# Multi-head attention followed by routed experts over 32 batches

A Trainium2 kernel in raw Bass, and a series of changes to it. Each change is traced through the code, then its result is given.

Each of the 32 batches is normalised, projected to queries, keys and values, attended over 16 heads and passed to four gated experts, with five engines running their own instruction streams. `over_batches` overlaps neighbouring batches: in one step an engine may prepare batch n + 1, attend batch n, finish the attention output of n - 1 and run the experts of n - 2. PE multiplies and transposes into the PSUM tensors `sc`, `up_a`, `up_b`, `pv` and `misc`, which ScalarE and DVE evacuate, while Pool does SBUF arithmetic and sync issues the DMAs. Queries and keys go through a DRAM scratch into two parities of `q_stack` and `k_stack`, which are blanked once at the start. Order between engines comes only from hand-counted semaphores.

## The inputs

The reference program's inputs, by name, type and shape:

~~~text
L0_attn_x: float32 [32, 256, 128]
L0_attn_w_qkv: float32 [384, 128]
L0_attn_w_out: float32 [128, 128]
L0_attn_b_out: float32 [128]
L0_ffn_router_w: float32 [128, 4]
L0_ffn_router_b: float32 [4]
L0_ffn_w1: float32 [4, 128, 512]
L0_ffn_w3: float32 [4, 128, 512]
L0_ffn_w2: float32 [4, 512, 128]
~~~

## The kernel

This version passes the check below. Parts that the changes do not touch are left out, as marked.

~~~python
import concourse.bass as bass
from concourse import mybir
from contextlib import ExitStack
def attention_then_experts_kernel(nc: bass.Bass, x: bass.AP, w_qkv: bass.AP, w_out: bass.AP, b_out: bass.AP,
                                  router_w: bass.AP, router_b: bass.AP, w1: bass.AP, w3: bass.AP, w2: bass.AP,
                                  out: bass.AP):
    F32 = mybir.dt.float32
    F32R = mybir.dt.float32r
    ALU = mybir.AluOpType
    ACT = mybir.ActivationFunctionType
    AX = mybir.AxisListType
    B, S, D = x.shape
    E, _, F = w1.shape
    H = 16
    HD = D // H
    SCALE = float(HD) ** -0.5
    EPS = 1e-5
    C = S // 128
    G = H // 4
    FB = F // 128
    NB = E * FB
    U = G * C
    MROW = 96
    KROWS = MROW + 2
    UP = NB // 2
    scratch = nc.dram_tensor("qk_scratch", [4, 128, S], F32).ap()
    def row_to_all(ap, n):
        return bass.AP(ap.tensor, ap.offset, [[0, 128], [1, n]])
    ctx = ExitStack()
    with ctx:
        def sb(name, shape, dt=F32):
            return ctx.enter_context(nc.sbuf_tensor(name, shape, dt))
        def sem(name):
            return ctx.enter_context(nc.semaphore(name))
        ident = sb("ident", [128, 128])
        proj_T = sb("proj_T", [128, 4, D])
        w1_hi = sb("w1_hi", [128, E, F], F32R)
        w1_lo = sb("w1_lo", [128, E, F], F32R)
        w3_hi = sb("w3_hi", [128, E, F], F32R)
        w3_lo = sb("w3_lo", [128, E, F], F32R)
        w2_sb = sb("w2_sb", [128, NB, D])
        rw_raw = sb("rw_raw", [128, E])
        rw_hi = sb("rw_hi", [128, E], F32R)
        rw_lo = sb("rw_lo", [128, E], F32R)
        b_out_all = sb("b_out_all", [128, D])
        router_b_all = sb("router_b_all", [128, E])
        earlier = sb("earlier", [128, E, E])
        x_in = sb("x_in", [128, C, D])
        xn = sb("xn", [128, C, D])
        xn_T = sb("xn_T", [128, S])
        qk = sb("qk", [128, 2 * S])
        qk_split = sb("qk_split", [128, 2, 2 * S], F32R)
        q_stack = [sb(f"q_stack{i}", [128, H, S], F32R) for i in range(2)]
        k_stack = [sb(f"k_stack{i}", [128, H, S], F32R) for i in range(2)]
        v_pad = [sb(f"v_pad{i}", [128, C, H, 32]) for i in range(2)]
        mx = sb("mx", [128, C, H])
        m_split = sb("m_split", [H // 2, 2, S], F32R)
        w_sq = sb("w_sq", [128, 2, 4 * S])
        poly = sb("poly", [128, U, 4 * S])
        o_T = sb("o_T", [128, G, S])
        den_r = sb("den_r", [128, C, H])
# ... lines 62 to 96 left out
        sc = ctx.enter_context(nc.psum_tensor("sc", [128, 2, 4 * S], F32))
        up_a = ctx.enter_context(nc.psum_tensor("up_a", [128, 2 * S], F32))
        up_b = ctx.enter_context(nc.psum_tensor("up_b", [128, 2 * S], F32))
        pv = ctx.enter_context(nc.psum_tensor("pv", [128, 2, S], F32))
        misc = ctx.enter_context(nc.psum_tensor("misc", [128, 512], F32))
        ld_proj = sem("ld_proj")
        ld_bias = sem("ld_bias")
        ld_experts = sem("ld_experts")
        ident_ok = sem("ident_ok")
        consts_ok = sem("consts_ok")
        consts_v = sem("consts_v")
        blank = [sem(f"blank{i}") for i in range(2)]
        split_ok = sem("split_ok")
        wT_full = sem("wT_full")
        proj_ok = sem("proj_ok")
        x_loaded = sem("x_loaded")
        xr_loaded = sem("xr_loaded")
        xres_ok = sem("xres_ok")
        agg_ok = sem("agg_ok")
# ... lines 116 to 172 left out
        RANK = 2 + E.bit_length() - 1
        GATE = 4
        def no(i, off):
            return 2 * i + off
        def has(i, off):
            return not isinstance(i, int) or 0 <= no(i, off) < B
        def after(eng, s, count):
            if not isinstance(count, int) or count > 0:
                eng.wait_ge(s, count)
        def pair_count(i, off, each):
            return (i + off // 2 + 1) * each
        def over_batches(eng, half_a, half_b):
            for n in range(-2, 4):
                half_a(n // 2, n % 2)
                half_b(n // 2, n % 2)
            with eng.Fori(2, B // 2 - 1) as i:
                for off in range(2):
                    half_a(i, off)
                    half_b(i, off)
            for n in range(B - 2, B + 2):
                half_a(n // 2, n % 2)
                half_b(n // 2, n % 2)
        def blank_stacks(eng, par):
            eng.memset(q_stack[par][0:MROW].bitcast(F32), 0.0).then_inc(blank[par], 1)
            eng.memset(k_stack[par][0:MROW].bitcast(F32), 0.0).then_inc(blank[par], 1)
            eng.wait_ge(blank[par], 2)
            eng.memset(k_stack[par][MROW:KROWS].bitcast(F32), 1.0).then_inc(blank[par], 1)
            eng.wait_ge(blank[par], 3)
        block = ctx.enter_context(nc.Block())
        @block.sync
        def _(sp):
            sp.dma_start(poly[:, 4, 0:3 * D].rearrange("p (s d) -> p s d", s=3),
                         w_qkv.rearrange("(s o) d -> o s d", s=3)).then_inc(ld_proj, 16)
            sp.dma_start(poly[:, 4, 3 * D:4 * D], w_out).then_inc(ld_proj, 16)
            def other_weights():
                sp.dma_start(b_out_all[:], row_to_all(b_out, D)).then_inc(ld_bias, 16)
                sp.dma_start(router_b_all[:], row_to_all(router_b, E)).then_inc(ld_bias, 16)
                sp.dma_start(rw_raw[:], router_w).then_inc(ld_bias, 16)
                sp.dma_start(poly[:, 0:2, :].rearrange("p a (b f) -> p (a b) f", b=2),
                             w1.rearrange("e d f -> d e f")).then_inc(ld_experts, 16)
                sp.dma_start(poly[:, 2:4, :].rearrange("p a (b f) -> p (a b) f", b=2),
                             w3.rearrange("e d f -> d e f")).then_inc(ld_experts, 16)
                sp.dma_start(w2_sb[:], w2.rearrange("e (c p) d -> p (e c) d", p=128)).then_inc(ld_experts, 16)
            def value(v):
                if not isinstance(v, int):
                    sp.compute_val(v)
                return v
            def address(offset):
                value(offset)
                value(offset * 4)
                return offset
            def batch_at(t, offset):
                return bass.AP(t.tensor, offset, [[D, 128], [128 * D, C], [1, D]])
            def first_half(i, off):
                n = no(i, off)
                par = (off + 1) % 2
                xn_used, x_from, y_from = value(n + 2), address((n + 2) * S * D), address(n * S * D)
                split, scratch_read, w_used = value(n + 2), value(pair_count(i, off, 128)), value(U * n)
                stored_qk, res_used = value(16 * (n + 2)), value(n)
                if has(i, off + 2):
                    after(sp, xn_ok, xn_used)
                    sp.dma_start(x_in[:], batch_at(x, x_from)).then_inc(x_loaded, 16)
                if isinstance(i, int) and n == -2:
                    other_weights()
                if has(i, off + 1):
                    after(sp, qk_ok, split)
                    after(sp, stacked[1 - par], scratch_read)
                    sp.dma_start(scratch.rearrange("a p t -> p a t"),
                                 qk_split[:].rearrange("p a t -> p (a t)").rearrange(
                                     "p (a t) -> p a t", t=S).bitcast(F32)).then_inc(qk_stored, 16)
                    after(sp, w_full, w_used)
                    sp.wait_ge(qk_stored, stored_qk)
                    if isinstance(i, int) and 0 <= n + 1 < 2:
                        sp.wait_ge(blank[par], 3)
                    for stack, parts in ((q_stack, (0, 0, 2, 2)), (k_stack, (1, 3, 1, 3))):
                        for r, part in enumerate(parts):
                            sp.dma_start(stack[par][HD * r:HD * (r + 1), :, :].bitcast(F32),
                                         scratch[part].rearrange("(h d) t -> d h t", d=HD)).then_inc(stacked[par], 16)
                if has(i, off):
                    after(sp, xres_ok, res_used)
                    sp.dma_start(x_res[:], batch_at(x, y_from)).then_inc(xr_loaded, 16)
            def second_half(i, off):
                n = no(i, off)
                m_split_at, added, out_at = [value(2 * (n + 1) + h + 1) for h in range(2)], value(E * C * (n - 1)), address((n - 2) * S * D)
                if has(i, off + 1):
                    par = (off + 1) % 2
                    for h in range(2):
                        heads = slice(h * H // 2, (h + 1) * H // 2)
                        sp.wait_ge(m_ok, m_split_at[h])
                        for a in range(2):
                            sp.dma_start(q_stack[par][MROW + a:MROW + a + 1, heads, :].bitcast(F32),
                                         m_split[:, a, :].bitcast(F32)).then_inc(m_stacked[h][par], 16)
                if has(i, off - 2):
                    par = off % 2
                    sp.wait_ge(acc_ok, added)
                    sp.dma_start(batch_at(out, out_at), y_acc[par][:]).then_inc(stored[par], 16)
            over_batches(sp, first_half, second_half)
            for par in range(2):
                sp.wait_ge(stored[par], 16 * (B // 2))
        @block.gpsimd
        def _(pool):
# ... lines 274 to 278 left out
            nc.gpsimd.memset(three_halves[:], 1.5).then_inc(consts_ok, 1)
            pool.wait_ge(consts_ok, 3)
            nc.gpsimd.affine_select(out=ident[:], in_=ident[:], compare_op=ALU.not_equal, fill=1.0, base=0,
                                    pattern=[[-1, 128]], channel_multiplier=1).then_inc(ident_ok, 1)
            nc.gpsimd.affine_select(out=earlier[:], in_=earlier[:], compare_op=ALU.is_ge, fill=0.0, base=-1,
                                    pattern=[[1, E], [-1, E]], channel_multiplier=0).then_inc(consts_ok, 1)
            pool.wait_ge(consts_ok, 4)
            def first_half(i, off):
                if has(i, off + 1):
                    m = no(i, off) + 1
                    pool.wait_ge(qk_out, m + 1)
                    after(pool, qk_stored, 16 * m)
                    nc.gpsimd.tensor_tensor(qk_split[:, 0, :], qk[:], zero[:].to_broadcast([128, 2 * S]), ALU.add).then_inc(qk_hi_ok, 1)
                    pool.wait_ge(qk_hi_ok, m + 1)
                    nc.gpsimd.tensor_tensor(qk_split[:, 1, :], qk[:], qk_split[:, 0, :].bitcast(F32),
                                            ALU.subtract).then_inc(qk_ok, 1)
                if isinstance(i, int) and no(i, off) == -1:
                    blank_stacks(pool, 1)
                if isinstance(i, int) and no(i, off) == 0:
                    pool.wait_ge(ld_bias, 16 * 3)
                if has(i, off):
                    m = no(i, off)
                    pool.wait_ge(xr_loaded, 16 * (m + 1))
                    after(pool, y_ok, C * m)
                    for c in range(C):
                        last = nc.gpsimd.tensor_tensor(x_resb[:, c, :], x_res[:, c, :], b_out_all[:], ALU.add)
                    last.then_inc(xres_ok, 1)
            def second_half(i, off):
                lo, hi = (0 if has(i, off - 1) else C), (2 * C if has(i, off + 2) else C)
                if lo < hi:
                    n = no(i, off)
                    k = n + 2
                    s = slice(lo, hi)
                    pool.wait_ge(agg_ok, k + 1)
                    nc.gpsimd.tensor_tensor(var_eps[:, s], mean_var[:, s, 1], eps_all[:, s], ALU.add).then_inc(var_ok, 1)
                    pool.wait_ge(var_ok, k + 1)
                    nc.gpsimd.tensor_tensor(half_var[:, s], var_eps[:, s], minus_half[:, s],
                                            ALU.mult).then_inc(newton_step, 1)
                    pool.wait_ge(rstd0_ok, k + 1)
                    nc.gpsimd.tensor_tensor(newton[:, s], rstd0[:, s], rstd0[:, s], ALU.mult).then_inc(newton_step, 1)
                    pool.wait_ge(newton_step, 4 * k + 2)
                    nc.gpsimd.tensor_tensor(newton[:, s], newton[:, s], half_var[:, s], ALU.mult).then_inc(newton_step, 1)
                    pool.wait_ge(newton_step, 4 * k + 3)
                    nc.gpsimd.tensor_tensor(newton[:, s], newton[:, s], three_halves[:, s],
                                            ALU.add).then_inc(newton_step, 1)
                    pool.wait_ge(newton_step, 4 * k + 4)
                    if has(i, off - 1):
                        after(pool, xn2T_full, n - 1)
                    if has(i, off + 2):
                        after(pool, xnT_full, n + 2)
                    nc.gpsimd.tensor_tensor(rstd[:, s], rstd0[:, s], newton[:, s], ALU.mult).then_inc(rstd_ok, 1)
                    nc.gpsimd.drain()
                    for t in range(lo, hi):
                        dst, src = ((xn2[:, t, :], y_acc[(off - 1) % 2][:, t, :]) if t < C
                                    else (xn[:, t - C, :], x_in[:, t - C, :]))
                        ins = nc.gpsimd.tensor_scalar(dst, src, mean_var[:, t, 0:1], rstd[:, t:t + 1], ALU.subtract,
                                                      ALU.mult)
                        if t == C - 1:
                            ins.then_inc(xn2_ok, 1)
                        if t == 2 * C - 1:
                            ins.then_inc(xn_ok, 1)
                if has(i, off - 1):
                    m = no(i, off) - 1
                    pool.wait_ge(xn2_out, m + 1)
                    after(pool, b_full, UP * m)
                    after(pool, lg_full, m)
                    nc.gpsimd.tensor_tensor(xn2_hi[:], xn2_T[:], zero[:].to_broadcast([128, S]), ALU.add).then_inc(xn2_hi_ok, 1)
                    pool.wait_ge(xn2_hi_ok, m + 1)
                    nc.gpsimd.tensor_tensor(xn2_lo[:], xn2_T[:], xn2_hi[:].bitcast(F32),
                                            ALU.subtract).then_inc(xn2_lo_ok, 1)
                    m = no(i, off) - 1
                    pool.wait_ge(compared, m + 1)
                    for c in range(C):
                        last = nc.gpsimd.tensor_tensor(equal[:, c], equal[:, c], earlier[:], ALU.mult)
                    last.then_inc(rank_step, 1)
                    pool.wait_ge(rank_step, RANK * m + 1)
                    nc.gpsimd.tensor_tensor(above[:].rearrange("p c i j -> p (c i j)"),
                                            above[:].rearrange("p c i j -> p (c i j)"),
                                            equal[:].rearrange("p c i j -> p (c i j)"),
                                            ALU.add).then_inc(rank_step, 1)
                    j, step = E // 2, 2
                    while j:
                        pool.wait_ge(rank_step, RANK * m + step)
                        dst = above[:, :, :, 0:j] if j > 1 else rank[:].unsqueeze(3)
                        nc.gpsimd.tensor_tensor(dst, above[:, :, :, 0:j], above[:, :, :, j:2 * j],
                                                ALU.add).then_inc(rank_step, 1)
                        j, step = j // 2, step + 1
            over_batches(pool, first_half, second_half)
        @block.scalar
        def _(act):
            def first_half(i, off):
                n = no(i, off)
                act.preload_act_table_set("silu_and_others")
                def square(u):
                    k = U * n + u
                    act.wait_ge(w_full, k + 1)
                    after(act, poly_ok, k - 1 if u > 1 else k - u)
                    nc.scalar.activation(w_sq[:, u % 2, :], sc[:, u % 2, :], ACT.Square).then_inc(sq_ok, 1)
                for u in range(U):
                    if 1 < u < U - 1 and has(i, off):
                        square(u)
                    if u == 2 and has(i, off + 1):
                        m, par = n + 1, (off + 1) % 2
                        act.wait_ge(v_full, m + 1)
                        act.wait_ge(consts_v, 4)
                        after(act, pv_full, G * (m - 1))
                        for c in range(C):
                            last = nc.scalar.copy(v_pad[par][:, c, :, 0:HD],
                                                  pv[:, 0, c * D:(c + 1) * D].rearrange("p (h d) -> p h d", d=HD))
                        last.then_inc(v_ok, 1)
                    if u == 5 and has(i, off - 1):
                        m = n - 1
                        act.wait_ge(attnT_full, m + 1)
                        after(act, res_full, m)
                        nc.scalar.copy(attn_T[:], misc[:, 0:S]).then_inc(attnT_ok, 1)
                    if has(i, off - 2):
                        k = UP * (n - 2) + u
                        act.wait_ge(a_full, k + 1)
                        after(act, hid_ok, k - 1 if u > 1 else k - u)
                        nc.scalar.activation(silu_a[:, u % 2, :], up_a[:], ACT.Silu).then_inc(silu_ok, 1)
                    if u == U - 1 and has(i, off):
                        square(u)
                    if u == 0 and has(i, off):
                        square(0)
                        square(1)
                    if u == 0 and has(i, off + 1):
                        m = n + 1
                        act.wait_ge(qk_full, m + 1)
                        after(act, qk_ok, m)
                        nc.scalar.copy(qk[:], misc[:]).then_inc(qk_out, 1)
            def second_half(i, off):
                n = no(i, off)
                act.preload_act_table_set("natural_log_exp_and_others")
                def log_of(g):
                    act.wait_ge(poly_ok, U * n + C * (g + 1))
                    nc.scalar.activation(poly[:, C * g:C * (g + 1), :], poly[:, C * g:C * (g + 1), :], ACT.Ln,
                                         bias=two[:]).then_inc(ln_ok, 1)
                def weights_of(g):
                    act.wait_ge(ln_ok, G * n + g + 1)
                    nc.scalar.activation(poly[:, C * g:C * (g + 1), :], poly[:, C * g:C * (g + 1), :], ACT.Exp,
                                         scale=-1.0).then_inc(p_ok, 1)
                if has(i, off):
                    log_of(0)
                if has(i, off):
                    log_of(1)
                lo, hi = (0 if has(i, off - 1) else C), (2 * C if has(i, off + 2) else C)
                if lo < hi:
                    k = n + 2
                    s = slice(lo, hi)
                    act.wait_ge(var_ok, k + 1)
                    nc.scalar.activation(ln_var[:, s], var_eps[:, s], ACT.Ln).then_inc(lnv_ok, 1)
                    act.wait_ge(lnv_ok, k + 1)
                    after(act, rstd_ok, k)
                    nc.scalar.activation(rstd0[:, s], ln_var[:, s], ACT.Exp, scale=-0.5).then_inc(rstd0_ok, 1)
                for g in range(G):
                    if has(i, off):
                        if 0 < g < G - 1:
                            log_of(g + 1)
                        weights_of(g)
                    if g == 1 and has(i, off - 1):
                        m = n - 1
                        act.wait_ge(xn2T_full, m + 1)
                        after(act, xn2_lo_ok, m)
                        nc.scalar.copy(xn2_T[:], misc[:, 0:S]).then_inc(xn2_out, 1)
                if has(i, off - 1):
                    m = n - 1
                    act.wait_ge(shift_ok, m + 1)
                    after(act, gates_ok, GATE * m)
                    nc.scalar.activation(exp_l[:], shifted[:], ACT.Exp).then_inc(exp_ok, 1)
            act.wait_ge(consts_v, 4)
            over_batches(act, first_half, second_half)
        @block.vector
        def _(dve):
            nc.vector.memset(two[:], 2.0).then_inc(consts_v, 1)
            for par in range(2):
                nc.vector.memset(v_pad[par][:], 0.0)
# ... lines 455 to 458 left out
            dve.wait_ge(wT_full, 1)
            by_part = misc[:].rearrange("p (s d) -> p s d", s=4)
            for part, factor in ((0, 1.0), (1, -SCALE), (2, 1.0), (3, 1.0)):
                nc.vector.tensor_scalar(proj_T[:, part, :], by_part[:, part, :], factor, None,
                                        ALU.mult).then_inc(proj_ok, 1)
            def split_weights(k, hi, lo, raw):
                nc.vector.tensor_copy(hi, raw).then_inc(split_ok, 1)
                dve.wait_ge(split_ok, 2 * k + 1)
                nc.vector.tensor_tensor(lo, raw, hi.bitcast(F32), ALU.subtract).then_inc(split_ok, 1)
            def split_w1():
                dve.wait_ge(ld_experts, 16 * 3)
                split_weights(0, w1_hi[:].rearrange("p e f -> p (e f)"), w1_lo[:].rearrange("p e f -> p (e f)"),
                              poly[:, 0:2, :].rearrange("p a n -> p (a n)"))
            def split_w3_and_router():
                split_weights(1, w3_hi[:].rearrange("p e f -> p (e f)"), w3_lo[:].rearrange("p e f -> p (e f)"),
                              poly[:, 2:4, :].rearrange("p a n -> p (a n)"))
                dve.wait_ge(ld_bias, 16 * 3)
                split_weights(2, rw_hi[:], rw_lo[:], rw_raw[:])
            def first_half(i, off):
                n = no(i, off)
                def hidden(u):
                    k = UP * (n - 2) + u
                    dve.wait_ge(b_full, k + 1)
                    dve.wait_ge(silu_ok, k + 1)
                    if u == 0:
                        after(dve, down_full, E * (n - 2))
                    nc.vector.tensor_tensor(hid[:, 2 * u:2 * u + 2, :].rearrange("p a t -> p (a t)"),
                                            silu_a[:, u % 2, :], up_b[:], ALU.mult).then_inc(hid_ok, 1)
                def polynomial(u):
                    k = U * n + u
                    dve.wait_ge(sq_ok, k + 1)
                    if u % C == 0:
                        after(dve, pv_full, G * (n - 1) + u // C + 1)
                    nc.vector.scalar_tensor_tensor(poly[:, u, :], w_sq[:, u % 2, :], 3.0, sc[:, u % 2, :],
                                                   ALU.add, ALU.mult).then_inc(poly_ok, 1)
                def gate_step(k):
                    m, par = n - 2, off % 2
# ... lines 496 to 514 left out
                if has(i, off + 1):
                    m = n + 1
                    dve.wait_ge(xnT_full, m + 1)
                    after(dve, v_full, m)
                    nc.vector.tensor_copy(xn_T[:], misc[:, 0:S]).then_inc(xnT_ok, 1)
                if isinstance(i, int) and n == -1:
                    blank_stacks(dve, 0)
                if isinstance(i, int) and n == 0:
                    split_w3_and_router()
                for u in range(U):
                    if has(i, off - 2):
                        hidden(u)
                    if has(i, off):
                        polynomial(u)
                    if u in (1, 2, 3, 4) and has(i, off - 2):
                        gate_step(u - 1)
                    if u in (2, 3) and has(i, off - 1):
                        m, c = n - 1, u - 2
                        by_head = (misc[:] if c == 0 else pv[:].rearrange("p a t -> p (a t)")).rearrange(
                            "p (h e) -> p h e", e=32)
                        dve.wait_ge(oq_full, C * m + c + 1)
# ... lines 536 to 556 left out
            def second_half(i, off):
# ... lines 558 to 572 left out
                def scores_max(u):
                    g, c = u // C, u % C
                    dve.wait_ge(s_full, U * (n + 1) + u + 1)
                    if u == 0:
                        after(dve, mT_full, 2 * (n + 1))
                    nc.vector.tensor_reduce(mx[:, c, 4 * g:4 * g + 4],
                                            sc[:, u % 2, :].rearrange("p (j t) -> p j t", j=4), AX.X, ALU.min,
                                            negate=True).then_inc(s_used, 1)
                def add_expert(e):
                    m, par = n - 2, off % 2
                    dve.wait_ge(down_full, E * m + e + 1)
                    bank = (up_a, up_b)[e % 2]
                    for c in range(C):
                        after(dve, acc_ok, E * C * m + C * e - (C - 1) + c if e else 0)
                        nc.vector.scalar_tensor_tensor(y_acc[par][:, c, :], bank[:, c * D:(c + 1) * D],
                                                       gates[par][:, c, e:e + 1], y_acc[par][:, c, :], ALU.mult,
                                                       ALU.add).then_inc(acc_ok, 1)
                def route_logits():
                    m = n - 1
                    dve.wait_ge(lg_full, m + 1)
                    after(dve, gates_ok, GATE * m)
                    for c in range(C):
# ... lines 595 to 603 left out
                def split_maxima(h):
                    m = n + 1
                    dve.wait_ge(mT_full, 2 * m + h + 1)
                    after(dve, m_stacked[1 - h][(off + h) % 2], pair_count(i, off + h, 32))
                    nc.vector.tensor_scalar(m_split[:, 0, :], misc[0:H // 2, 0:S], 1.0, None,
                                            ALU.add).then_inc(m_hi_ok, 1)
                    dve.wait_ge(m_hi_ok, 2 * m + h + 1)
                    nc.vector.scalar_tensor_tensor(m_split[:, 1, :], misc[0:H // 2, 0:S], 1.0,
                                                   m_split[:, 0, :].bitcast(F32), ALU.add,
                                                   ALU.subtract).then_inc(m_ok, 1)
# ... lines 614 to 642 left out
        def _(pe):
# ... lines 644 to 648 left out
            pe.wait_ge(proj_ok, 4)
            def exact(dst, lhs, rhs):
                terms = ((0, 0), (0, 1), (1, 0))
                for k, (a, b) in enumerate(terms):
                    last = nc.tensor.matmul(dst, lhs[a], rhs[b], start=(k == 0), stop=(k == len(terms) - 1))
                return last
            def weighted_values(i, off, g):
                n, par = no(i, off), off % 2
                pe.wait_ge(p_ok, G * n + g + 1)
                if g == 0:
                    pe.wait_ge(v_ok, n + 2 if has(i, off + 1) else n + 1)
                    after(pe, attn_ok, C * n)
                if g == 2:
                    pe.wait_ge(o_ok0, n + 1)
                for c in range(C):
                    for j in range(4):
                        last = nc.tensor.matmul(pv[32 * j:32 * j + 32, g % 2, :], v_pad[par][:, c, 4 * g + j, :],
                                                poly[:, C * g + c, j * S:(j + 1) * S], start=(c == 0),
                                                stop=(c == C - 1))
                last.then_inc(pv_full, 1)
            def up(u, dst, hi, lo, full):
                for half in range(2):
                    e, f = divmod(2 * u + half, FB)
                    fs = slice(f * 128, (f + 1) * 128)
                    last = exact(dst[:, half * S:(half + 1) * S], (hi[:, e, fs], lo[:, e, fs]),
                                 (xn2_hi[:], xn2_lo[:]))
                last.then_inc(full, 1)
            def up_a_unit(i, off, u):
                m = no(i, off)
                after(pe, silu_ok, UP * m + u)
                if u == 0:
                    after(pe, acc_ok, E * C * m - C)
                    pe.wait_ge(xn2_lo_ok, m + 1)
                up(u, up_a, w1_hi, w1_lo, a_full)
            def up_b_unit(i, off, u):
                m = no(i, off)
                after(pe, hid_ok, UP * m + u)
                if u == 0:
                    after(pe, acc_ok, E * C * m)
                up(u, up_b, w3_hi, w3_lo, b_full)
            oq = (misc, pv[:].rearrange("p a t -> p (a t)"))
            def distances(i, off, u):
# ... lines 691 to 694 left out
                else:
                    pe.wait_ge(poly_ok, U * m + u - 1)
                if u % (U // 2) == 0:
                    pe.wait_ge(m_stacked[u // (U // 2)][par], pair_count(i, off, 32))
# ... lines 699 to 703 left out
            def first_half(i, off):
# ... lines 705 to 717 left out
                for u in range(1, U):
                    if u < U - 1 and has(i, off):
                        distances(i, off, u)
                    if u == 1 and has(i, off + 1):
                        m = n + 1
                        pe.wait_ge(xnT_ok, m + 1)
                        nc.tensor.matmul(misc[:, 0:S], proj_T[:, 0, :], xn_T[:], start=True, stop=True)
                        nc.tensor.matmul(misc[:, S:2 * S], proj_T[:, 1, :], xn_T[:], start=True,
                                         stop=True).then_inc(qk_full, 1)
                    if u == 2 and has(i, off + 1):
                        m = n + 1
                        after(pe, o_ok1, n)
                        for c in range(C):
                            last = nc.tensor.matmul(pv[:, 0, c * D:(c + 1) * D], xn_T[:, c * 128:(c + 1) * 128],
                                                    proj_T[:, 2, :], start=True, stop=True)
                        last.then_inc(v_full, 1)
                    if u == 5 and has(i, off - 1):
                        m = n - 1
                        pe.wait_ge(attn_ok, C * (m + 1))
                        for c in range(C):
                            last = nc.tensor.transpose(misc[:, c * 128:(c + 1) * 128], attn[:, c, :], ident[:])
                        last.then_inc(attnT_full, 1)
                    if u == 6 and has(i, off - 1):
                        m = n - 1
                        pe.wait_ge(attnT_ok, m + 1)
                        for c in range(C):
                            last = nc.tensor.matmul(misc[:, c * D:(c + 1) * D], attn_T[:, c * 128:(c + 1) * 128],
                                                    proj_T[:, 3, :], start=True, stop=True)
                        last.then_inc(res_full, 1)
                    if has(i, off - 2):
# ... lines 748 to 752 left out
                    if u in (2, 3) and has(i, off - 1):
# ... lines 754 to 765 left out
                        for g in range(G):
                            last = nc.tensor.transpose(oq[c][:, g * 128:(g + 1) * 128],
                                                       o_T[:, g, c * 128:(c + 1) * 128], ident[:])
                        last.then_inc(oq_full, 1)
            def second_half(i, off):
                n = no(i, off)
                if isinstance(i, int) and n == 0:
                    pe.wait_ge(split_ok, 6)
                    pe.wait_ge(ld_experts, 16 * 3)
                def scores(u):
                    m, par = n + 1, (off + 1) % 2
                    g, c = u // C, u % C
                    if u < 2:
                        after(pe, poly_ok, U * m - 1 + u)
                        if u == 0:
                            pe.wait_ge(stacked[par], pair_count(i, off + 1, 128))
                    else:
                        pe.wait_ge(s_used, U * m + u - 1)
                    for j in range(4):
                        last = nc.tensor.matmul(sc[:, u % 2, j * S:(j + 1) * S],
                                                q_stack[par][0:MROW, 4 * g + j, c * 128:(c + 1) * 128],
                                                k_stack[par][0:MROW, 4 * g + j, :], start=True, stop=True)
                    last.then_inc(s_full, 1)
                def down(e):
# ... lines 790 to 802 left out
                    last.then_inc(down_full, 1)
                def maxima_T(h):
                    pe.wait_ge(s_used, U * (n + 1) + (h + 1) * U // 2)
                    if h == 0:
                        pe.wait_ge(qk_out, n + 2)
                        after(pe, xn2_out, n)
                    elif has(i, off - 1):
                        pe.wait_ge(lg_ok, n)
                    else:
                        pe.wait_ge(m_ok, 2 * (n + 1) + 1)
                    for c in range(C):
                        last = nc.tensor.transpose(misc[0:H // 2, c * 128:(c + 1) * 128],
                                                   mx[:, c, h * H // 2:(h + 1) * H // 2], ident[:])
                    last.then_inc(mT_full, 1)
                def router_operand():
                    m = n - 1
                    pe.wait_ge(xn2_ok, m + 1)
                    pe.wait_ge(y_ok, C * (m + 1))
                    for c in range(C):
                        last = nc.tensor.transpose(misc[:, c * 128:(c + 1) * 128], xn2[:, c, :], ident[:])
                    last.then_inc(xn2T_full, 1)
                def router_logits():
                    m = n - 1
                    pe.wait_ge(xn2_lo_ok, m + 1)
                    if has(i, off + 1):
                        pe.wait_ge(m_ok, 2 * (n + 1) + 1)
                    for c in range(C):
                        cs = slice(c * 128, (c + 1) * 128)
                        last = exact(misc[:, c * E:(c + 1) * E], (xn2_hi[:, cs], xn2_lo[:, cs]), (rw_hi[:], rw_lo[:]))
                    last.then_inc(lg_full, 1)
                for u in range(U):
                    if has(i, off + 1):
                        scores(u)
                    if u == 0 and has(i, off - 2):
                        down(0)
# ... lines 838 to 847 left out
                    if u == 6 and has(i, off + 1):
                        maxima_T(0)
                if has(i, off):
                    weighted_values(i, off, 1)
                if has(i, off - 1):
                    router_logits()
                if has(i, off - 1):
                    up_a_unit(i, off - 1, 0)
                if has(i, off):
                    weighted_values(i, off, 2)
                if has(i, off + 1):
                    maxima_T(1)
                if has(i, off - 1):
                    up_b_unit(i, off - 1, 0)
            over_batches(pe, first_half, second_half)
_INS = ['L0_attn_x', 'L0_attn_w_qkv', 'L0_attn_w_out', 'L0_attn_b_out', 'L0_ffn_router_w', 'L0_ffn_router_b',
        'L0_ffn_w1', 'L0_ffn_w3', 'L0_ffn_w2']
_OUTS = [((32, 256, 128), 'float32')]
def kernel(**inputs):
# ... lines 867 to 872 left out
    for name in _INS:
        a = _np.ascontiguousarray(inputs[name])
        arrays[f"in_{name}_dram"] = a
        args.append(nc.dram_tensor(f"in_{name}_dram", a.shape, _mybir.dt.from_np(a.dtype), kind="ExternalInput").ap())
    for i, (shape, dtype) in enumerate(_OUTS):
        dt = _mybir.dt.from_np(_np.dtype(dtype))
        args.append(nc.dram_tensor(f"out_{i}_dram", shape, dt, kind="ExternalOutput").ap())
# ... lines 880 to 884 left out
~~~

## The check

Each version is built for the chip and then run in the instruction-level simulator with its race detector on. The run must end, and the outputs must be finite and agree with the reference within bounds. A version can fail by a data race (a PSUM bank conflict among them), a semaphore race, a deadlock, NaN or inf, wrong values, a read of memory that it has not written, or a refusal by the build. The simulator fills memory that was never written with NaN and refuses most reads of bytes that still belong to an earlier tile.

## Change 1, to the kernel above

~~~diff
--- before.py
+++ after.py
@@ -192,12 +192,12 @@
             for n in range(B - 2, B + 2):
                 half_a(n // 2, n % 2)
                 half_b(n // 2, n % 2)
-        def blank_stacks(eng, par):
+        def blank_q(eng, par):
             eng.memset(q_stack[par][0:MROW].bitcast(F32), 0.0).then_inc(blank[par], 1)
+        def blank_k(eng, par):
             eng.memset(k_stack[par][0:MROW].bitcast(F32), 0.0).then_inc(blank[par], 1)
-            eng.wait_ge(blank[par], 2)
+        def blank_k_ones(eng, par):
             eng.memset(k_stack[par][MROW:KROWS].bitcast(F32), 1.0).then_inc(blank[par], 1)
-            eng.wait_ge(blank[par], 3)
         block = ctx.enter_context(nc.Block())
         @block.sync
         def _(sp):
@@ -283,6 +283,8 @@
             nc.gpsimd.affine_select(out=earlier[:], in_=earlier[:], compare_op=ALU.is_ge, fill=0.0, base=-1,
                                     pattern=[[1, E], [-1, E]], channel_multiplier=0).then_inc(consts_ok, 1)
             pool.wait_ge(consts_ok, 4)
+            blank_k_ones(pool, 0)
+            pool.wait_ge(blank[0], 1)
             def first_half(i, off):
                 if has(i, off + 1):
                     m = no(i, off) + 1
@@ -293,7 +295,11 @@
                     nc.gpsimd.tensor_tensor(qk_split[:, 1, :], qk[:], qk_split[:, 0, :].bitcast(F32),
                                             ALU.subtract).then_inc(qk_ok, 1)
                 if isinstance(i, int) and no(i, off) == -1:
-                    blank_stacks(pool, 1)
+                    blank_q(pool, 1)
+                    blank_k(pool, 1)
+                    pool.wait_ge(blank[1], 2)
+                    blank_k_ones(pool, 1)
+                    pool.wait_ge(blank[1], 3)
                 if isinstance(i, int) and no(i, off) == 0:
                     pool.wait_ge(ld_bias, 16 * 3)
                 if has(i, off):
@@ -476,6 +482,8 @@
                 split_weights(2, rw_hi[:], rw_lo[:], rw_raw[:])
             def first_half(i, off):
                 n = no(i, off)
+                if isinstance(i, int) and n == -1:
+                    blank_q(dve, 0)
                 def hidden(u):
                     k = UP * (n - 2) + u
                     dve.wait_ge(b_full, k + 1)
@@ -518,7 +526,7 @@
                     after(dve, v_full, m)
                     nc.vector.tensor_copy(xn_T[:], misc[:, 0:S]).then_inc(xnT_ok, 1)
                 if isinstance(i, int) and n == -1:
-                    blank_stacks(dve, 0)
+                    blank_k(dve, 0)
                 if isinstance(i, int) and n == 0:
                     split_w3_and_router()
                 for u in range(U):
~~~

The change splits `blank_stacks` into `blank_q`, `blank_k` and `blank_k_ones`, and for parity 0 moves the ones to Pool's prologue and the `q_stack` zeros earlier on DVE. Two things are to be checked: whether `pool.wait_ge(blank[0], 1)` can be met only by Pool's own memset, and whether `blank[0]` reaches 3 only after all three parity-0 memsets finish.

In Pool's prologue `blank_k_ones(pool, 0)` adds 1 to `blank[0]`, and `pool.wait_ge(blank[0], 1)` follows. DVE adds to the same semaphore. `blank_k(dve, 0)` stands behind `dve.wait_ge(xnT_full, m + 1)`, so it needs the transposed `xn`, which Pool writes only after its prologue. `blank_q(dve, 0)` stands at the top of `first_half` for n == -1, ahead of that wait, and no printed wait in front of it needs Pool past its prologue.

The Trainium skill's architecture page says that engines run in parallel and synchronize only through semaphores. Either Pool's ones or DVE's `q_stack` zeros can therefore take `blank[0]` from 0 to 1. Pool's wait can pass on DVE's increment while its own memset is unfinished. That is a semaphore race on `blank[0]`.

For the second place, Pool adds 1 and DVE adds 2, and sync awaits `blank[par]` at 3, so that count does need all three memsets. Rows 96:98 and 0:96 of `k_stack[0]` are disjoint. On a chip sync's wait still guards the stacks; the ambiguous wait itself breaks the check's rule.

Verdict: it fails with a semaphore race.

Result: the version failed with a semaphore race.

~~~text
SemaphoreRace: DVE (I-1657) increments semaphore 106:blank0 from 1 to 2 and is not ordered after Pool (I-356)'s wait for it >= 1, which can be met by Pool (I-354) (incremented it to 1) and also by this update: on hardware the wait may pass after either.
~~~

## Change 2, to the kernel above

~~~diff
--- before.py
+++ after.py
@@ -731,13 +731,13 @@
                             last = nc.tensor.matmul(pv[:, 0, c * D:(c + 1) * D], xn_T[:, c * 128:(c + 1) * 128],
                                                     proj_T[:, 2, :], start=True, stop=True)
                         last.then_inc(v_full, 1)
-                    if u == 5 and has(i, off - 1):
+                    if u == 4 and has(i, off - 1):
                         m = n - 1
                         pe.wait_ge(attn_ok, C * (m + 1))
                         for c in range(C):
                             last = nc.tensor.transpose(misc[:, c * 128:(c + 1) * 128], attn[:, c, :], ident[:])
                         last.then_inc(attnT_full, 1)
-                    if u == 6 and has(i, off - 1):
+                    if u == 5 and has(i, off - 1):
                         m = n - 1
                         pe.wait_ge(attnT_ok, m + 1)
                         for c in range(C):
~~~

The change issues PE's transposes of `attn` at `u == 4` and the output projection at `u == 5`, each one unit earlier, and leaves ScalarE's order alone. Two things are to be checked: whether PE, before waiting on `attnT_ok` at `u == 5`, has issued all that ScalarE needs to reach its `attn_T` copy, and whether `misc` is free when the earlier transposes write it.

Ahead of its `attn_T` copy ScalarE has `square(0)` to `square(5)`, the `qk` and `v_pad` copies, and the Silu steps 0 to 4. `square(5)` needs `distances(i, off, 5)`, which opens PE's pass 5, before the projection. `qk_full` and `v_full` come from passes 1 and 2, and `attnT_full` from pass 4. Unit 0 of `up_a` went out in the preceding `second_half`; the `if has(i, off - 2):` block comes once per pass, seven passes for the seven units left, so units 0 to 4 precede pass 5. Everything ScalarE needs from PE stands in front of the `attnT_ok` wait.

`misc` holds the `qk` product after pass 1 and the `c == 0` transposes of `o_T` after pass 2; the `c == 1` ones go to `pv`. DVE reads them through `by_head` at its u = 2 and 3 to form `attn`. `pe.wait_ge(attn_ok, C * (m + 1))` requires both halves before `misc` is overwritten. It can be met at pass 4: DVE's `hidden`, `polynomial` and `by_head` work up to u = 3 needs PE only up to pass 3. The projection rewrites `misc` only after `attnT_ok`, when ScalarE has read it. Both places hold.

Verdict: it passes the check.

Result: the version passed the check.

## Change 3, on top of change 2

~~~diff
--- before.py
+++ after.py
@@ -377,7 +377,7 @@
                 for u in range(U):
                     if 1 < u < U - 1 and has(i, off):
                         square(u)
-                    if u == 2 and has(i, off + 1):
+                    if u == 5 and has(i, off + 1):
                         m, par = n + 1, (off + 1) % 2
                         act.wait_ge(v_full, m + 1)
                         act.wait_ge(consts_v, 4)
@@ -386,7 +386,7 @@
                             last = nc.scalar.copy(v_pad[par][:, c, :, 0:HD],
                                                   pv[:, 0, c * D:(c + 1) * D].rearrange("p (h d) -> p h d", d=HD))
                         last.then_inc(v_ok, 1)
-                    if u == 5 and has(i, off - 1):
+                    if u == 4 and has(i, off - 1):
                         m = n - 1
                         act.wait_ge(attnT_full, m + 1)
                         after(act, res_full, m)
@@ -731,13 +731,13 @@
                             last = nc.tensor.matmul(pv[:, 0, c * D:(c + 1) * D], xn_T[:, c * 128:(c + 1) * 128],
                                                     proj_T[:, 2, :], start=True, stop=True)
                         last.then_inc(v_full, 1)
-                    if u == 4 and has(i, off - 1):
+                    if u == 5 and has(i, off - 1):
                         m = n - 1
                         pe.wait_ge(attn_ok, C * (m + 1))
                         for c in range(C):
                             last = nc.tensor.transpose(misc[:, c * 128:(c + 1) * 128], attn[:, c, :], ident[:])
                         last.then_inc(attnT_full, 1)
-                    if u == 5 and has(i, off - 1):
+                    if u == 6 and has(i, off - 1):
                         m = n - 1
                         pe.wait_ge(attnT_ok, m + 1)
                         for c in range(C):
~~~

The change returns PE's `attn` transposes and output projection to `u == 5` and `u == 6`, and moves ScalarE's `v_pad` copy to `u == 5` and its `attn_T` copy to `u == 4`. Two things are to be checked: whether the `v_pad` copy can read `pv` before PE's `u == 3` transposes reuse it, and whether `attnT_full` can arrive without later ScalarE work.

At n = 1, PE's pass 2 writes the values of batch 2 into `pv[:, 0, :]` and counts `v_full`. Its pass 3 transposes go to `oq[1]`, which is all of `pv`, so they cover those values. ScalarE's `v_pad` copy alone takes them out, bringing `v_ok` to 3. The pass 3 transposes must stand behind that copy; unheld, they would destroy the values unread. The copy is now at ScalarE's u == 5.

The `attn_T` copy is now at u == 4 and waits for `attnT_full` >= 1. That increment comes from PE's pass 5, behind pass 3 on PE and behind `pe.wait_ge(attn_ok, C * (m + 1))`, here 2. DVE's second half of `attn` needs `oq_full` >= 2, which pass 3 supplies.

The circle closes. ScalarE at u == 4 waits in `square(4)` for PE's pass 4, ahead of the `attn_T` copy that needs pass 5; PE is held at pass 3 until `v_ok` is 3; that count comes from ScalarE's u == 5. The Trainium skill's PSUM page calls ScalarE's queue strict FIFO, so the later `v_pad` copy cannot pass the parked `square(4)`. The kernel deadlocks.

Verdict: it deadlocks.

Result: the version deadlocked.

~~~text
DeadlockException: Deadlock detected!
simulate(): machine quiescent with 22 timeline(s) still parked — deadlock:
  core 0 I-121: parked on SemWait { wait: SyncWait { sync_type: semaphore, id: 137, ant_name: Some("m_ok"), wait_mode: sem_ge_imm, wait_value: Some(5), wait_reg: None }, receive_overhead_ns: 0 }
  core 0 I-1780: parked on SemWait { wait: SyncWait { sync_type: semaphore, id: 150, ant_name: Some("oq_full"), wait_mode: sem_ge_imm, wait_value: Some(2), wait_reg: None }, receive_overhead_ns: 7 }
  core 0 I-1782: parked on DeviceAcquire { device: Engine { engine: DVE, component: WAIT_STAGE }, role: OTHER, parts: DeviceParts { mask: 65535, mode: 0 } }
  core 0 I-1784: parked on DeviceAcquire { device: Engine { engine: DVE, component: WAIT_STAGE }, role: OTHER, parts: DeviceParts { mask: 65535, mode: 0 } }
[cut]
~~~

## Change 4, to the kernel above

~~~diff
--- before.py
+++ after.py
@@ -106,6 +106,7 @@
         consts_ok = sem("consts_ok")
         consts_v = sem("consts_v")
         blank = [sem(f"blank{i}") for i in range(2)]
+        ones_ok = [sem(f"ones_ok{i}") for i in range(2)]
         split_ok = sem("split_ok")
         wT_full = sem("wT_full")
         proj_ok = sem("proj_ok")
@@ -192,12 +193,12 @@
             for n in range(B - 2, B + 2):
                 half_a(n // 2, n % 2)
                 half_b(n // 2, n % 2)
-        def blank_stacks(eng, par):
+        def blank_q(eng, par):
             eng.memset(q_stack[par][0:MROW].bitcast(F32), 0.0).then_inc(blank[par], 1)
+        def blank_k(eng, par):
             eng.memset(k_stack[par][0:MROW].bitcast(F32), 0.0).then_inc(blank[par], 1)
-            eng.wait_ge(blank[par], 2)
-            eng.memset(k_stack[par][MROW:KROWS].bitcast(F32), 1.0).then_inc(blank[par], 1)
-            eng.wait_ge(blank[par], 3)
+        def blank_k_ones(eng, par):
+            eng.memset(k_stack[par][MROW:KROWS].bitcast(F32), 1.0).then_inc(ones_ok[par], 1)
         block = ctx.enter_context(nc.Block())
         @block.sync
         def _(sp):
@@ -243,7 +244,8 @@
                     after(sp, w_full, w_used)
                     sp.wait_ge(qk_stored, stored_qk)
                     if isinstance(i, int) and 0 <= n + 1 < 2:
-                        sp.wait_ge(blank[par], 3)
+                        sp.wait_ge(blank[par], 2)
+                        sp.wait_ge(ones_ok[par], 1)
                     for stack, parts in ((q_stack, (0, 0, 2, 2)), (k_stack, (1, 3, 1, 3))):
                         for r, part in enumerate(parts):
                             sp.dma_start(stack[par][HD * r:HD * (r + 1), :, :].bitcast(F32),
@@ -283,6 +285,8 @@
             nc.gpsimd.affine_select(out=earlier[:], in_=earlier[:], compare_op=ALU.is_ge, fill=0.0, base=-1,
                                     pattern=[[1, E], [-1, E]], channel_multiplier=0).then_inc(consts_ok, 1)
             pool.wait_ge(consts_ok, 4)
+            blank_k_ones(pool, 0)
+            pool.wait_ge(ones_ok[0], 1)
             def first_half(i, off):
                 if has(i, off + 1):
                     m = no(i, off) + 1
@@ -293,7 +297,11 @@
                     nc.gpsimd.tensor_tensor(qk_split[:, 1, :], qk[:], qk_split[:, 0, :].bitcast(F32),
                                             ALU.subtract).then_inc(qk_ok, 1)
                 if isinstance(i, int) and no(i, off) == -1:
-                    blank_stacks(pool, 1)
+                    blank_q(pool, 1)
+                    blank_k(pool, 1)
+                    pool.wait_ge(blank[1], 2)
+                    blank_k_ones(pool, 1)
+                    pool.wait_ge(ones_ok[1], 1)
                 if isinstance(i, int) and no(i, off) == 0:
                     pool.wait_ge(ld_bias, 16 * 3)
                 if has(i, off):
@@ -476,6 +484,8 @@
                 split_weights(2, rw_hi[:], rw_lo[:], rw_raw[:])
             def first_half(i, off):
                 n = no(i, off)
+                if isinstance(i, int) and n == -1:
+                    blank_q(dve, 0)
                 def hidden(u):
                     k = UP * (n - 2) + u
                     dve.wait_ge(b_full, k + 1)
@@ -518,7 +528,7 @@
                     after(dve, v_full, m)
                     nc.vector.tensor_copy(xn_T[:], misc[:, 0:S]).then_inc(xnT_ok, 1)
                 if isinstance(i, int) and n == -1:
-                    blank_stacks(dve, 0)
+                    blank_k(dve, 0)
                 if isinstance(i, int) and n == 0:
                     split_w3_and_router()
                 for u in range(U):
~~~

The change divides `blank_stacks` into `blank_q`, `blank_k` and `blank_k_ones`, with parity 0's ones on Pool under `ones_ok[0]` and its zeros on DVE under `blank[0]`. Two things are to be checked: whether sync's waits on `blank[par]` and `ones_ok[par]` together cover every memset of that parity, and whether Pool's and DVE's unordered writes to `k_stack[0]` touch disjoint partitions.

For parity 0 DVE runs `blank_q` and `blank_k`, each adding 1 to `blank[0]`, and Pool's prologue runs `blank_k_ones`, adding 1 to `ones_ok[0]`. Sync awaits 2 and 1 at n = -1, before the stack DMAs. For parity 1 Pool issues all three at n = -1: `blank[1]` reaches 2 and `ones_ok[1]` reaches 1, and sync awaits these at n = 0. Each semaphore is incremented by a single engine, and 2 and 1 are its full totals, so each wait covers every memset it counts. `pool.wait_ge(ones_ok[0], 1)` is met by the memset just above it. DVE's `blank_q` precedes the `xnT_full` wait, and `blank_k` follows a copy that lies upstream of the stack DMAs, so sync's wait closes no circle.

In `k_stack[0]` Pool writes `MROW:KROWS`, partitions 96 and 97, and DVE writes `0:MROW`, partitions 0 to 95. They share no byte, so their order is immaterial. PE's `scores` waits for `stacked[par]`, counted by DMAs that sync issues after both waits, so PE reads finished rows.

Verdict: it passes the check.

Result: the version passed the check.
